# A change to a kernel

A Trainium2 kernel in raw Bass. Each change is traced through the code before it is run; then its result is given, and at the end why.

## The reference

~~~python
import numpy as np
import jax
import jax.numpy as jnp
def _softmax(x, axis=-1):
    return jax.nn.softmax(x, axis=axis)
def _gelu(x):
    return jax.nn.gelu(x, approximate=True)
def _silu(x):
    return jax.nn.silu(x)
def _sigmoid(x):
    return jax.nn.sigmoid(x)
def _layernorm(x, axis=-1, eps=1e-05):
    m = jnp.mean(x, axis=axis, keepdims=True)
    v = jnp.var(x, axis=axis, keepdims=True)
    return (x - m) / jnp.sqrt(v + eps)
def _scatter_add(tgt, idx, src, axis=0):
    return tgt.at[idx].add(src)
def _segment_sum(src, seg, n):
    return jax.ops.segment_sum(src, seg, n)
kernel_name = 'mk_seq_preln_d1_jaxref_r4_3fe075'
def setup_inputs(seed: int=0):
    np.random.seed(seed)
    _w = jnp.asarray
    def _L0_attn_setup():
        import math
        import jax, jax.numpy as jnp
        import numpy as np
        HIDDEN = 256
        NUM_HEADS = 16
        NUM_QUERIES = 2
        NUM_Q_HEADS = NUM_HEADS * NUM_QUERIES
        HEAD_DIM = 64
        Q_DIM = NUM_Q_HEADS * HEAD_DIM
        KV_DIM = NUM_HEADS * HEAD_DIM
        BATCH, SEQ = (4, 256)
        def _alibi_slopes(num_heads: int) -> np.ndarray:
            closest_pow2 = 2 ** int(math.floor(math.log2(num_heads)))
            base = 2.0 ** (-2.0 ** (-(math.log2(closest_pow2) - 3)))
            powers = np.arange(1, closest_pow2 + 1, dtype=np.float32)
            slopes = base ** powers
            if closest_pow2 != num_heads:
                extra_base = 2.0 ** (-2.0 ** (-(math.log2(2 * closest_pow2) - 3)))
                extra_powers = np.arange(1, 2 * (num_heads - closest_pow2) + 1, 2, dtype=np.float32)
                slopes = np.concatenate([slopes, extra_base ** extra_powers])
            return slopes[:num_heads].astype(np.float32)
        ALIBI_SLOPES = jnp.asarray(_alibi_slopes(NUM_Q_HEADS))
        key = jax.random.key(seed)
        k1, k2, k3 = jax.random.split(key, 3)
        inputs = jax.random.normal(k1, (BATCH, SEQ, HIDDEN), dtype=jnp.float32)
        W_qkv = jax.random.normal(k2, (HIDDEN, Q_DIM + 2 * KV_DIM), dtype=jnp.float32) * (1.0 / math.sqrt(HIDDEN))
        W_out = jax.random.normal(k3, (Q_DIM, HIDDEN), dtype=jnp.float32) * (1.0 / math.sqrt(Q_DIM))
        return {'inputs': inputs, 'W_qkv': W_qkv, 'W_out': W_out}
    _L0_attn_in = _L0_attn_setup()
    def _L0_ffn_setup():
        import jax, jax.numpy as jnp
        import numpy as np
        D_MODEL, D_FF, RANK = (256, 1024, 64)
        B, S = (4, 1024)
        key = jax.random.key(seed)
        ks = jax.random.split(key, 7)
        return {'x': jax.random.normal(ks[0], (B, S, D_MODEL), dtype=jnp.float32), 'U1': jax.random.normal(ks[1], (D_MODEL, RANK), dtype=jnp.float32) * 0.02, 'V1': jax.random.normal(ks[2], (RANK, D_FF), dtype=jnp.float32) * 0.02, 'b1': jnp.zeros((D_FF,), dtype=jnp.float32), 'U2': jax.random.normal(ks[3], (D_FF, RANK), dtype=jnp.float32) * 0.02, 'V2': jax.random.normal(ks[4], (RANK, D_MODEL), dtype=jnp.float32) * 0.02, 'b2': jnp.zeros((D_MODEL,), dtype=jnp.float32)}
    _L0_ffn_in = _L0_ffn_setup()
    _d = {'L0_attn_inputs': _L0_attn_in['inputs'], 'L0_attn_W_qkv': _L0_attn_in['W_qkv'], 'L0_attn_W_out': _L0_attn_in['W_out'], 'L0_ffn_U1': _L0_ffn_in['U1'], 'L0_ffn_V1': _L0_ffn_in['V1'], 'L0_ffn_b1': _L0_ffn_in['b1'], 'L0_ffn_U2': _L0_ffn_in['U2'], 'L0_ffn_V2': _L0_ffn_in['V2'], 'L0_ffn_b2': _L0_ffn_in['b2']}
    _x0 = _d['L0_attn_inputs']
    _d['L0_attn_inputs'] = jax.random.normal(jax.random.fold_in(jax.random.key(seed), 1), (16, 512, 256), dtype=_x0.dtype)
    del _x0
    return _d
def reference(L0_attn_inputs, L0_attn_W_qkv, L0_attn_W_out, L0_ffn_U1, L0_ffn_V1, L0_ffn_b1, L0_ffn_U2, L0_ffn_V2, L0_ffn_b2):
    def _L0_attn_ref(inputs, W_qkv, W_out):
        import math
        import jax, jax.numpy as jnp
        import numpy as np
        HIDDEN = 256
        NUM_HEADS = 16
        NUM_QUERIES = 2
        NUM_Q_HEADS = NUM_HEADS * NUM_QUERIES
        HEAD_DIM = 64
        Q_DIM = NUM_Q_HEADS * HEAD_DIM
        KV_DIM = NUM_HEADS * HEAD_DIM
        BATCH, SEQ = (4, 256)
        def _alibi_slopes(num_heads: int) -> np.ndarray:
            closest_pow2 = 2 ** int(math.floor(math.log2(num_heads)))
            base = 2.0 ** (-2.0 ** (-(math.log2(closest_pow2) - 3)))
            powers = np.arange(1, closest_pow2 + 1, dtype=np.float32)
            slopes = base ** powers
            if closest_pow2 != num_heads:
                extra_base = 2.0 ** (-2.0 ** (-(math.log2(2 * closest_pow2) - 3)))
                extra_powers = np.arange(1, 2 * (num_heads - closest_pow2) + 1, 2, dtype=np.float32)
                slopes = np.concatenate([slopes, extra_base ** extra_powers])
            return slopes[:num_heads].astype(np.float32)
        ALIBI_SLOPES = jnp.asarray(_alibi_slopes(NUM_Q_HEADS))
        B, S, _ = inputs.shape
        qkv = inputs @ W_qkv
        q = qkv[..., :Q_DIM].reshape(B, S, NUM_Q_HEADS, HEAD_DIM).transpose(0, 2, 1, 3)
        k = qkv[..., Q_DIM:Q_DIM + KV_DIM].reshape(B, S, NUM_HEADS, HEAD_DIM).transpose(0, 2, 1, 3)
        v = qkv[..., Q_DIM + KV_DIM:].reshape(B, S, NUM_HEADS, HEAD_DIM).transpose(0, 2, 1, 3)
        k = jnp.repeat(k, NUM_QUERIES, axis=1)
        v = jnp.repeat(v, NUM_QUERIES, axis=1)
        pos = jnp.arange(S)
        rel = (pos[None, :] - pos[:, None]).astype(jnp.float32)
        bias = ALIBI_SLOPES[:, None, None] * rel[None, :, :]
        scores = jnp.einsum('bhqd,bhkd->bhqk', q, k) / math.sqrt(HEAD_DIM)
        scores = scores + bias[None]
        causal = pos[:, None] >= pos[None, :]
        scores = jnp.where(causal[None, None], scores, -jnp.inf)
        attn = jax.nn.softmax(scores, axis=-1)
        out = jnp.einsum('bhqk,bhkd->bhqd', attn, v)
        out = out.transpose(0, 2, 1, 3).reshape(B, S, Q_DIM)
        return out @ W_out
    def _L0_ffn_ref(x, U1, V1, b1, U2, V2, b2):
        import jax, jax.numpy as jnp
        import numpy as np
        D_MODEL, D_FF, RANK = (256, 1024, 64)
        B, S = (4, 1024)
        P = jnp.einsum('bsd,dr->bsr', x, U1)
        H = jax.nn.gelu(jnp.einsum('bsr,rf->bsf', P, V1) + b1)
        Q = jnp.einsum('bsf,fr->bsr', H, U2)
        return jnp.einsum('bsr,rd->bsd', Q, V2) + b2
    x = L0_attn_inputs
    x = x + _L0_attn_ref(_layernorm(x, axis=-1), L0_attn_W_qkv, L0_attn_W_out)
    x = x + _L0_ffn_ref(_layernorm(x, axis=-1), L0_ffn_U1, L0_ffn_V1, L0_ffn_b1, L0_ffn_U2, L0_ffn_V2, L0_ffn_b2)
    return x
_drawn_inputs = setup_inputs
def setup_inputs(seed=0):
    import zlib
    import numpy as np
    out = dict(_drawn_inputs(seed))
    spreads = {'L0_ffn_b1': (0.0, 0.8), 'L0_ffn_b2': (0.0, 0.8)}
    factors = {'L0_ffn_U1': 8.0, 'L0_ffn_V1': 8.0, 'L0_ffn_U2': 8.0, 'L0_ffn_V2': 8.0}
    for name, (base, spread) in spreads.items():
        noise = np.random.default_rng([zlib.crc32(name.encode()), seed]).standard_normal(out[name].shape)
        drawn = base * np.exp(spread * noise) if base else spread * noise
        out[name] = jnp.asarray(drawn.astype(out[name].dtype))
    for name, factor in factors.items():
        out[name] = (out[name] * factor).astype(out[name].dtype)
    return out
~~~

## The kernel

This version passes the check below. Parts that the changes do not touch are left out, as marked.

~~~python
from contextlib import ExitStack
import concourse.bass as bass
from concourse import mybir
F32 = mybir.dt.float32
F16 = mybir.dt.float16
BF16 = mybir.dt.bfloat16
ALU = mybir.AluOpType
ACT = mybir.ActivationFunctionType
P = 128
D = 256
DC = D // P
S = 512
T = S // P
HD = 64
KV = 16
QD = 2 * KV * HD
KD = KV * HD
FF = 1024
FC = FF // P
RANK = 64
RING = 8
SEG = 5
AUG = 10
AUG0, MAX0 = 64, 96
ATT = 7
EPS = 1e-5
W_SCALE, WO_SCALE, FFN_SCALE = 16.0, 32.0, 8.0
Q_OUT = 1.0 / (W_SCALE * 8.0)
KV_OUT = 1.0 / W_SCALE
SCORE_BLOCKS = [[(0, 0, 0, 512)], [(1, 0, 0, 512)],
                [(0, 1, 0, 384), (0, 3, 384, 128)], [(1, 1, 0, 384), (1, 3, 384, 128)],
                [(0, 2, 0, 256), (1, 2, 256, 256)]]
P_AT = {(h, kt): (n, off) for n, blocks in enumerate(SCORE_BLOCKS) for h, kt, off, _ in blocks}
MAX_BLOCKS = [[(0, 3, 0)], [(0, 2, 0), (0, 0, 384)], [(0, 1, 0), (1, 1, 256)],
              [(1, 3, 0)], [(1, 2, 0), (1, 0, 384)]]
K_DMAS, Q_DMAS = 6, 4
MAX_SEG, K_SEG, V_SEG, O_SEG = 2, 0, 4, 4
OUT_RING, OUT_GROUP, OUT_LAG, OUT_SEG = 8, 4, 12, 4
X_LOAD = 1
ST1_AT = {(4 + t, 2): t for t in range(T)}
AG1_AT = {(4 + t, 3): t for t in range(T)}
VE1_AT, RS1_AT, NMR1_AT = (7, 4), (8, 2), (8, 4)
LN1_AT = {(9 + t, 3): t for t in range(T)}
RSTD2_AT = {(9 + t, 0): t for t in range(T)}
LN2_AT = {(9 + t, 2): t for t in range(T)}
LN2_T_AT = {(9 + t, 3): t for t in range(T)}
U1_AT = {(9 + t, 4): t for t in range(T)}
H_PAIRS = {(13, 1): 0, (15, 1): 1, (1, 1): 2, (3, 1): 3}
SPLIT_PAIRS = {(13, 2): 0, (15, 2): 1, (1, 2): 2, (3, 2): 3}
U2_PAIRS = {(14, 3): 0, (0, 3): 1, (2, 3): 2, (4, 3): 3}
END_H_PAIRS = {(13, 1): 0, (14, 1): 1, (15, 1): 2, (0, 1): 3}
END_SPLIT_PAIRS = {(13, 2): 0, (14, 2): 1, (15, 2): 2, (0, 2): 3}
END_U2_PAIRS = {(14, 3): 0, (15, 3): 1, (0, 3): 2, (1, 3): 3}
QF_AT, Y_AT, STORE_AT = (5, 0), (5, 3), 5
X_PAIRS = {(15, 3): 0, (15, 4): 1}
def before(s, n, lag):
    return divmod(SEG * s + n - lag, SEG)
def q_segment(s):
    return 2 if s % 2 else 1
def q_lag(s):
    return 1
def k_lag(s):
    return 1
def v_lag(s):
    return 1 if s >= 8 else 0
SKIP_BANK = (6, 7)
def projection_order():
# ... lines 68 to 95 left out
BANKS = 3
PROJ = {use: k % BANKS for k, use in enumerate(projection_order())}
MULTIPLES = (1, 2, 4, 8, 16, 32, 64, 80, 128, 192)
FREE = 1
FIRST, MID, LAST, TAIL = "first", "mid", "last", "tail"
def steps(mode):
    return range(STORE_AT + 1) if mode == TAIL else range(KV)
class Count:
    def __init__(self, i, regs=None, times=1, plus=0):
        self.i, self.regs, self.times, self.plus = i, regs, times, plus
    def __add__(self, n):
        return Count(self.i, self.regs, self.times, self.plus + n)
    __radd__ = __add__
    def __sub__(self, n):
        return self + -n
    def __mul__(self, n):
        return Count(self.i, self.regs, self.times * n, self.plus * n)
    __rmul__ = __mul__
    def __gt__(self, n):
        return bool(self.regs) or self.value() > n
    def value(self):
        return self.i * self.times + self.plus
def out_use(s):
    return (s - OUT_LAG) % KV // OUT_GROUP, (s - OUT_LAG) % KV % OUT_GROUP
def out_before(i, s):
    kv = s - ATT - 1
    return 16 * i + (kv - OUT_RING) // OUT_GROUP * OUT_GROUP + OUT_GROUP
def out_in(mode, s):
    return mode in (FIRST, MID) if s >= OUT_LAG else mode in (MID, LAST)
def in_stage(mode, s, lag):
    return s >= lag if mode == FIRST else s < lag if mode == LAST else mode == MID
def layer(nc, x, w_qkv, w_out, u1, v1, b1, u2, v2, b2, k_aug, q_aug, ident_d, ident_b_d, causal_d, out):
    B = x.shape[0]
    ctx = ExitStack()
    with ctx:
        def sb(name, shape, dt):
            return ctx.enter_context(nc.sbuf_tensor(name, shape, dt))
        def psum(name):
            return ctx.enter_context(nc.psum_tensor(name, [P, 512], F32))
        def sem(name):
            return ctx.enter_context(nc.semaphore(name))
# ... lines 137 to 144 left out
        ident = sb("ident", [P, P], F32)
        ident_b = sb("ident_bf16", [P, P], BF16)
        causal = sb("causal", [P, S], BF16)
        nhalf = sb("nhalf", [P, T], F32)
        qab = sb("q_operands", [P, 2, RING, 2, S], F16)
# ... lines 150 to 155 left out
        v_lo = sb("v_lo", [P, T, KV, HD], F16)
        p_f = sb("p_f32", [P, 3, 512], F32)
        p_hi = sb("p_hi", [P, 2, SEG, 512], F16)
        p_lo = sb("p_lo", [P, 2, SEG, 512], F16)
# ... lines 160 to 191 left out
        proj_bank = [psum(f"proj{b}") for b in range(BANKS)]
        w_in = [sem(f"w_in{n}") for n in range(4)]
        ident_in, const_in, split_hi, split_done, set_done = sem("ident_in"), sem("const_in"), sem("split_hi"), sem("split_done"), sem("set_done")
        zeroed, qaug_in, x_in, k_rows = sem("zeroed"), sem("qaug_in"), sem("x_in"), sem("k_rows_set")
        xres_in, y_out = [sem(f"xres_in{t}") for t in range(T)], sem("y_out")
        qdup_in = [sem(f"qdup_in{r}") for r in range(RING)]
        kdup_in = [sem(f"kdup_in{r}") for r in range(RING // 2)]
        kaug_in = [sem(f"kaug_in{r}") for r in range(RING // 2)]
        m_in = [sem("m_in0"), sem("m_in1")]
        ot_in = [sem("ot_in0"), sem("ot_in1")]
        pe_scores, pe_max, pe_av, pe_m = sem("pe_scores"), sem("pe_max"), sem("pe_av"), sem("pe_m")
        pe_ln1, pe_ln2, pe_q, pe_k, pe_v = sem("pe_ln1"), sem("pe_ln2"), sem("pe_q"), sem("pe_k"), sem("pe_v")
        pe_op, pe_pp, pe_h, pe_u2, pe_y = sem("pe_op"), sem("pe_pp"), sem("pe_h"), sem("pe_u2"), sem("pe_y")
        hi_q, hi_k, hi_v, hi_o, hi_m = sem("hi_q"), sem("hi_k"), sem("hi_v"), sem("hi_o"), sem("hi_m")
        hi_ln1, hi_ln2, hi_pp, hi_qf = sem("hi_ln1"), sem("hi_ln2"), sem("hi_pp"), sem("hi_qf")
        exp_done, hi_p, lo_p = sem("exp_done"), sem("hi_p"), sem("lo_p")
        gelu_done, hi_h, lo_h = sem("gelu_done"), sem("hi_h"), sem("lo_h")
        u_acc = sem("ffn_q_sum_done")
        max_done, lo_q, lo_k, lo_v, lo_o, lo_m = sem("max_done"), sem("lo_q"), sem("lo_k"), sem("lo_v"), sem("lo_o"), sem("lo_m")
        lo_ln1, lo_ln2, lo_pp, lo_qf = sem("lo_ln1"), sem("lo_ln2"), sem("lo_pp"), sem("lo_qf")
        recip_done, o_done, y_done, b2_done = sem("recip_done"), sem("o_done"), sem("y_done"), sem("b2_done")
        st1, ag1, ve1, rs1, xn_done = sem("ln1_stats"), sem("ln1_aggr"), sem("ln1_veps"), sem("ln1_rstd"), sem("ln1_done")
        nm1 = sem("ln1_neg_mean_rstd")
        acc_done, st2, ag2, ve2, rs2, x2n_done = sem("acc_done"), sem("ln2_stats"), sem("ln2_aggr"), sem("ln2_veps"), sem("ln2_rstd"), sem("ln2_done")
        gate = sem("gate")
        block = ctx.enter_context(nc.Block())
        def at(count):
            if not isinstance(count, Count):
                return count
            if not count.regs:
                return count.value()
            if not count.plus:
                return count.regs[count.times]
            count.regs["eng"].reg_add(count.regs["target"], count.regs[count.times], count.plus)
            return count.regs["target"]
        def max_place(s, n):
            return max_bank[(SEG * s + n) % 2], 2
        def iterations(name, eng, body):
            body(Count(0), FIRST)
            for i in range(1, B):
                body(Count(i), MID)
            body(Count(B), LAST)
            body(Count(B + 1), TAIL)
        def ffn_batch(i, s):
            return i - 1 if s >= 8 else i - 2
        def ffn_in(i, s):
            return 0 <= ffn_batch(i, s).value() < B
        def at_end(f):
            return f.value() == B - 1
        def h_pairs(i, s):
            return {} if not ffn_in(i, s) else END_H_PAIRS if at_end(ffn_batch(i, s)) else H_PAIRS
        def split_pairs(i, s):
            return {} if not ffn_in(i, s) else END_SPLIT_PAIRS if at_end(ffn_batch(i, s)) else SPLIT_PAIRS
        def u2_pairs(i, s):
            return {} if not ffn_in(i, s) else END_U2_PAIRS if at_end(ffn_batch(i, s)) else U2_PAIRS
        def h_place(f, c):
            return max_bank[c % 2] if at_end(f) else proj_bank[PROJ["h", c]]
        def u_place(f, pair):
            return score_bank[pair % 2] if at_end(f) else proj_bank[PROJ["u", pair]]
        def out_place(mode, s):
            if mode == LAST and s >= OUT_LAG - T:
                return (max_bank + score_bank)[out_use(s)[1]]
            return proj_bank[PROJ["out", s]]
        def x_src(b):
            return x[b].rearrange("(t p) d -> p t d", p=P)
        @block.sync
        def _(sp):
# ... lines 259 to 275 left out
            sp.dma_start(small[:, 1792:1792 + DC * RANK].rearrange("p (c r) -> p c r", r=RANK),
                         u1.rearrange("(c p) r -> p c r", p=P)).then_inc(w_in[3], 16)
            sp.dma_start(causal[:, :], causal_d).then_inc(const_in, 16)
            sp.dma_start(ident_b[:, :], ident_b_d).then_inc(const_in, 16)
            sp.dma_start(b1c[:, :], b1).then_inc(const_in, 16)
            sp.dma_start(b2b[:, :], b2.rearrange("(o d) -> o d", o=1).to_broadcast([P, D])).then_inc(const_in, 16)
# ... lines 282 to 284 left out
            def body(i, mode):
                for s in steps(mode):
                    g = i * KV + s
                    if mode in (FIRST, MID):
                        if s % 2 == 1:
                            r0 = (s - 1) % RING
                            if SEG * (i * KV + s - 7) > 0:
                                sp.wait_ge(pe_scores, at(SEG * (i * KV + s - 7)))
                            sp.dma_start(kb[AUG0:AUG0 + AUG, r0:r0 + 2, :],
                                         k_aug[:, s - 1:s + 1, :]).then_inc(kaug_in[r0 // 2], 16)
                            sp.wait_ge(hi_k, at(i * (KV // 2) + (s + 1) // 2))
                            for j in range(2):
                                mine = ks[0][j * HD:(j + 1) * HD, :]
                                sp.dma_start(kb[0:HD, r0 + j, :], mine).then_inc(kdup_in[r0 // 2], 16)
                                sp.dma_start(ka[HD:P, r0 + j, :], mine).then_inc(kdup_in[r0 // 2], 16)
                            sp.wait_ge(lo_k, at(i * (KV // 2) + (s + 1) // 2))
                            for j in range(2):
                                sp.dma_start(ka[0:HD, r0 + j, :], ks[1][j * HD:(j + 1) * HD, :]).then_inc(kdup_in[r0 // 2], 16)
                    if in_stage(mode, s, ATT + 2):
                        slot, kv = (s - 1) % 2, (s - ATT - 2) % KV
                        sp.wait_ge(lo_o, at(g - ATT - 1))
                        sp.sem_inc(gate, 1)
                        sp.dma_start_transpose(ot[:, kv % OUT_RING, :, :].rearrange("p a (t q) -> p (a t) q", q=P),
                                               o_hl[:, slot, :, :].rearrange("p a q -> p (a q)")).then_inc(ot_in[slot], 16)
                    if s % 4 == 2 and in_stage(mode, s, 6):
                        gr = i * 4 + (s - 6) // 4
                        sp.wait_ge(lo_m, at(gr + 1))
                        r0 = (s - 6) % RING
                        for part in range(2):
                            sp.dma_start(qb[MAX0 + part:MAX0 + part + 1, r0:r0 + 4, :, :].rearrange("o a b (t q) -> o (a b t) q", q=P),
                                         mt[part][:, :]).then_inc(m_in[(s - 6) // 4 % 2], 16)
                    if mode in (FIRST, MID):
                        r = s % RING
                        if s % 2 == 0 and SEG * (i * KV + s - 7) > 0:
                            sp.wait_ge(pe_scores, at(SEG * (i * KV + s - 7)))
                            sp.sem_inc(gate, 1)
                        sp.wait_ge(hi_q, at(g + 1))
                        for h in range(2):
                            mine = qs[0][h * HD:(h + 1) * HD, s % 2, :]
                            sp.dma_start(qab[0:HD, :, r, h, :], mine.unsqueeze(1).to_broadcast([HD, 2, S])).then_inc(qdup_in[r], 16)
                        sp.wait_ge(lo_q, at(g + 1))
                        for h in range(2):
                            sp.dma_start(qa[HD:P, r, h, :], qs[1][h * HD:(h + 1) * HD, s % 2, :]).then_inc(qdup_in[r], 16)
                    if s in range(OUT_LAG - 2, OUT_LAG + 2) and mode in (FIRST, MID):
                        t = s - (OUT_LAG - 2)
                        if 16 * i + t - 3 > 0:
                            sp.wait_ge(acc_done, at(16 * i + t - 3))
                        sp.dma_start(xacc[:, t, :], x_src(i.value())[:, t, :]).then_inc(xres_in[t], 16)
                    if s == X_LOAD and mode in (FIRST, MID):
                        sp.wait_ge(pe_ln1, at(2 * (i + 1)))
                        sp.dma_start(xt[:, :, :], x_src((i + 1).value() % B)).then_inc(x_in, 16)
                    if s == STORE_AT and ffn_in(i, s):
                        done = ffn_batch(i, s)
                        sp.wait_ge(y_done, at(2 * (done + 1) + FREE))
                        sp.dma_start(out[done.value()].rearrange("(t p) d -> p t d", p=P), x2[:, :, :]).then_inc(y_out, 16)
# ... lines 340 to 343 left out
        def _(pe):
# ... lines 345 to 347 left out
            pe.sem_inc(pe_y, FREE)
            def mm(out_ap, lhs, rhs, start, stop):
                return nc.tensor.matmul(out_ap, lhs, rhs, start=start, stop=stop, skip_group_check=True)
            def split_mm(out_ap, lhs, rhs, first=True, last=True):
                mm(out_ap, lhs[1], rhs[0], first, False)
                mm(out_ap, lhs[0], rhs[1], False, False)
                return mm(out_ap, lhs[0], rhs[0], False, last)
            pe.wait_ge(ident_in, 16)
            def transpose_x(b, pair):
                bank = proj_bank[PROJ["x", pair]]
                if pair == 0:
                    pe.wait_ge(xn_done, at(T * (b + 1)))
                for c in range(DC):
                    for t in range(2):
                        col = (c * 2 + t) * P
                        last = nc.tensor.transpose(bank[:, col:col + P], xt[:, 2 * pair + t, c * P:(c + 1) * P], ident[:, :])
                last.then_inc(pe_ln1, 1)
# ... lines 365 to 368 left out
            def body(i, mode):
                def next_proj(use, semaphore, count):
                    b = PROJ[use]
                    if b in proj_free:
                        read, times = proj_free[b]
                        pe.wait_ge(read, at(times))
                    proj_free[b] = (semaphore, count)
                    return proj_bank[b]
                def scores(s, n):
                    a = i * KV + s - ATT
                    r = (s - ATT) % RING
                    if n == 0:
                        if (s - ATT) % 4 == 0:
                            q4 = (s - ATT) // 4
                            pe.wait_ge(m_in[q4 % 2], at(32 * (2 * i + q4 // 2 + 1)))
                    if SEG * a + n - 1 > 0:
                        pe.wait_ge(exp_done, at(SEG * a + n - 1))
                    bank = score_bank[(SEG * s + n) % 2]
                    for h, kt, off, width in SCORE_BLOCKS[n]:
                        keys = slice(kt * P, (kt + 1) * P)
                        o = bank[:, off:off + width]
                        mm(o, ka[:, r, keys], qa[:, r, h, kt * P:S], True, False)
                        mm(o[:, 0:P], causal[:, S - P:S], ident_b[:, :], False, False)
                        last = mm(o, kb[:, r, keys], qb[:, r, h, kt * P:S], False, True)
                    last.then_inc(pe_scores, 1)
                def max_scores(s, n):
                    g = i * KV + s - 2
                    r = (s - 2) % RING
                    if n == 0:
                        use = 2 * i + (s - 2) // RING + 1
                        pe.wait_ge(qdup_in[r], at(Q_DMAS * 16 * use))
                        if s % 2 == 0:
                            pe.wait_ge(kdup_in[r // 2], at(K_DMAS * 16 * use))
                            pe.wait_ge(kaug_in[r // 2], at(16 * use))
                    bank, back = max_place(s, n)
                    if SEG * g + n + 1 - back > 0:
                        pe.wait_ge(max_done, at(SEG * g + n + 1 - back))
                    for h, qt, off in MAX_BLOCKS[n]:
                        width = (qt + 1) * P
                        last = mm(bank[:, off:off + width], qb[0:MAX0, r, h, qt * P:(qt + 1) * P],
                                  kb[0:MAX0, r, 0:width], True, True)
                    last.then_inc(pe_max, 1)
                def transpose_max(s):
                    gr = i * 4 + (s - 6) // 4
                    bank = next_proj(("max", s), lo_m, gr + 1)
                    pe.wait_ge(max_done, at(4 * SEG * (gr + 1)))
                    nc.tensor.transpose(bank[0:8 * T, 0:P], mcol[:, (s - 6) // 4 % 2, :, :].rearrange("p c t -> p (c t)"),
                                        ident[:, :]).then_inc(pe_m, 1)
                def attend(s, h):
                    a = i * KV + s - ATT - 1
                    kv, slot = (s - ATT - 1) % KV, (s - 1) % 2
                    if h == 0:
                        pe.wait_ge(lo_p, at(SEG * (a + 1)))
                        if kv % 8 == 0:
                            pe.wait_ge(lo_v, at(i * 8 + (4 if kv == 0 else 0)))
                    if 2 * a + h > 0:
                        pe.wait_ge(o_done, at(2 * a + h))
                    first = True
                    for qt in range(T):
                        for kt in range(qt + 1):
                            n, off = P_AT[h, kt]
                            cols = slice(off + (qt - kt) * P, off + (qt - kt + 1) * P)
                            o = o_bank[:, qt * (HD + 1):(qt + 1) * (HD + 1)]
                            mm(o, p_lo[:, slot, n, cols], v_hi[:, kt, kv, :], kt == 0, False)
                            mm(o[:, 0:HD], p_hi[:, slot, n, cols], v_lo[:, kt, kv, :], False, False)
                            last = mm(o, p_hi[:, slot, n, cols], v_hi[:, kt, kv, :], False, kt == qt)
                    last.then_inc(pe_av, 1)
                def project(bank, col, semaphore):
                    for c in range(DC):
                        last = split_mm(bank[:, :], [w[:, c, col:col + P] for w in wqkv],
                                        [v[:, c, :] for v in xnt], c == 0, c == DC - 1)
                    last.then_inc(semaphore, 1)
                def project_v(s):
                    t, half = s % 8, s // 8
                    bank = next_proj(("v", s), lo_v, i * 8 + half * 4 + t + 1)
                    col = QD + KD + half * 512
                    for c in range(DC):
                        last = split_mm(bank[:, :], [v[:, c, t * P:(t + 1) * P] for v in xnt],
                                        [w[:, c, col:col + 512] for w in wqkv], c == 0, c == DC - 1)
                    last.then_inc(pe_v, 1)
                def project_out(s):
                    group, t = out_use(s)
                    bank = next_proj(("out", s), acc_done, 16 * i + s - OUT_LAG + 1)
                    if t == 0:
                        for slot in range(2):
                            pe.wait_ge(ot_in[slot], at(16 * (8 * i + (s - OUT_LAG) // 2 + 2)))
                    for k in range(OUT_GROUP):
                        kv = OUT_GROUP * group + k
                        last = split_mm(bank[:, 0:D], [ot[:, kv % OUT_RING, part, t * P:(t + 1) * P] for part in range(2)],
                                        [w[:, kv, :] for w in wo], k == 0, k == OUT_GROUP - 1)
                    last.then_inc(pe_op, 1)
                def project_out_end():
                    pe.wait_ge(max_done, SEG * KV * B)
                    pe.wait_ge(exp_done, SEG * KV * B)
                    pe.wait_ge(ot_in[0], 16 * 8 * B)
                    pe.wait_ge(ot_in[1], 16 * (8 * B - 1))
# ... lines 465 to 474 left out
                def transpose_x2(t):
                    u = (i - 1) * 4 + t
                    bank = next_proj(("ln2", t), lo_ln2, u + 1)
                    pe.wait_ge(x2n_done, at(u + 1))
                    for c in range(DC):
                        last = nc.tensor.transpose(bank[:, c * P:(c + 1) * P], x2n[:, c * P:(c + 1) * P], ident[:, :])
                    last.then_inc(pe_ln2, 1)
                def ffn_p(t):
                    u = (i - 1) * 4 + t
                    bank = next_proj(("p", t), lo_pp, u + 1)
                    pe.wait_ge(lo_ln2, at(u + 1))
                    for c in range(DC):
                        last = split_mm(bank[0:RANK, 0:P], [w[:, c, :] for w in u1s],
                                        [v[:, c, :] for v in x2nt], c == 0, c == DC - 1)
                    last.then_inc(pe_pp, 1)
                def ffn_h(f, pair):
                    for c in (2 * pair, 2 * pair + 1):
# ... lines 492 to 501 left out
                        mm(bank[:, :], v1s[1][:, c * P:(c + 1) * P], pp[:, :], True, False)
                        mm(bank[:, :], v1s[0][:, c * P:(c + 1) * P], pp[:, :], False, True).then_inc(pe_h, 1)
                def ffn_u2(f, pair):
                    if at_end(f):
# ... lines 506 to 512 left out
                    for c in (2 * pair, 2 * pair + 1):
                        pe.wait_ge(hi_h, at(f * FC + c + 1))
                        mm(bank[:, :], u2s[:, c, :], h_hi[:, c % 2, :], c % 2 == 0, False)
                        pe.wait_ge(lo_h, at(f * FC + c + 1 + FREE))
                        mm(bank[:, :], u2s[:, c, :], h_lo[:, c % 2, :], False, c % 2 == 1).then_inc(pe_u2, 1)
                def ffn_y(f, pair):
                    bank = next_proj(("y", pair), y_done, 2 * f + pair + 1 + FREE)
                    if pair == 0:
                        pe.wait_ge(lo_qf, at(f + 1 + FREE))
                    for t in range(2):
                        tok = slice((2 * pair + t) * P, (2 * pair + t + 1) * P)
                        last = split_mm(bank[:, t * D:(t + 1) * D], [qf_hi[:, tok], qf_lo[:, tok]],
                                        [v[:, :] for v in v2s])
                    last.then_inc(pe_y, 1)
                for s in steps(mode):
# ... lines 528 to 534 left out
                    for n in range(SEG):
# ... lines 536 to 539 left out
                        if n == MAX_SEG and s % 4 == 2 and in_stage(mode, s, 6):
                            transpose_max(s)
                        if in_stage(mode, s, 2):
                            max_scores(s, n)
                        if (s, n) in X_PAIRS and mode in (FIRST, MID):
# ... lines 545 to 554 left out
                        if n == q_segment(s) and mode in (FIRST, MID):
                            if s == 0:
                                pe.wait_ge(lo_ln1, at(2 * (i + 1)))
                            project(next_proj(("q", s), lo_q, i * KV + s + 1), s * P, pe_q)
                        if n in (1, 3) and in_stage(mode, s, ATT + 1):
                            attend(s, n // 2)
                        if (s, n) in LN2_T_AT and mode != FIRST:
# ... lines 562 to 573 left out
        def _(act):
            def copy(out_ap, in_ap, scale=1.0):
                return nc.scalar.activation(out_ap, in_ap, ACT.Copy, scale=scale)
# ... lines 577 to 580 left out
            def high_x(b, pair):
                act.wait_ge(pe_ln1, at(2 * b + pair + 1))
                copy(xnt[0][:, :, pair * 256:(pair + 1) * 256],
                     proj_bank[PROJ["x", pair]][:, :].rearrange("p (c q) -> p c q", c=DC)).then_inc(hi_ln1, 1)
# ... lines 585 to 596 left out
                 FFN_SCALE).then_inc(split_hi, 1)
            act.wait_ge(const_in, 64)
            def body(i, mode):
                def proj(*use):
                    return proj_bank[PROJ[use]]
                def exponentiate(s, n):
                    count = SEG * (i * KV + s - ATT) + n
                    act.wait_ge(pe_scores, at(count + 1))
                    back = 2 if s == 0 and n < 2 else 3
                    if count - back + 1 > 0:
                        act.wait_ge(lo_p, at(count - back + 1))
                    k = SEG * s + n
                    nc.scalar.activation(p_f[:, k % 3, :], score_bank[k % 2][:, :], ACT.Exp).then_inc(exp_done, 1)
                def high_p(s, n):
                    a = i * KV + s - ATT
                    act.wait_ge(exp_done, at(SEG * a + n + 1))
                    if n == 0:
                        if 2 * (a - 1) > 0:
                            act.wait_ge(pe_av, at(2 * (a - 1)))
                    k = (SEG * s + n) % (SEG * KV)
                    copy(p_hi[:, s % 2, n, :], p_f[:, k % 3, :]).then_inc(hi_p, 1)
                def high_k(s):
                    act.wait_ge(pe_k, at(i * (KV // 2) + (s + 1) // 2))
                    landed = K_DMAS * 16 * (2 * i + (s - 3) // RING + 1)
                    if landed > 0:
                        act.wait_ge(kdup_in[(s - 3) % RING // 2], at(landed))
                    copy(ks[0][:, :], proj("k", s)[:, :], KV_OUT).then_inc(hi_k, 1)
                def high_q(s):
                    g = i * KV + s
                    act.wait_ge(pe_q, at(g + 1))
                    landed = Q_DMAS * 16 * (2 * i + (s - 2) // RING + 1)
                    if landed > 0:
                        act.wait_ge(qdup_in[(s - 2) % RING], at(landed))
                    copy(qs[0][:, s % 2, :], proj("q", s)[:, :], Q_OUT).then_inc(hi_q, 1)
                for s in steps(mode):
                    g = i * KV + s
                    if mode == FIRST and s == ATT:
                        act.wait_ge(set_done, 1)
                    for n in range(SEG):
                        if n == q_segment(s) + 1 and mode in (FIRST, MID):
                            high_q(s)
                        if n > 0 and in_stage(mode, s, ATT):
                            high_p(s, n - 1)
                        if n == 0 and in_stage(mode, s, ATT + 1):
                            if s > 0:
                                high_p(s - 1, SEG - 1)
                            else:
                                a = i * KV - ATT - 1
                                act.wait_ge(exp_done, at(SEG * (a + 1)))
                                copy(p_hi[:, 1, SEG - 1, :], p_f[:, (SEG * KV - 1) % 3, :]).then_inc(hi_p, 1)
                        if in_stage(mode, s, ATT):
                            exponentiate(s, n)
                        if n == MAX_SEG and s % 4 == 2 and in_stage(mode, s, 6):
                            gr = i * 4 + (s - 6) // 4
                            act.wait_ge(pe_m, at(gr + 1))
                            q4 = (s - 6) // 4 - 1
                            if 32 * (2 * i + q4 // 2 + 1) > 0:
                                act.wait_ge(m_in[q4 % 2], at(32 * (2 * i + q4 // 2 + 1)))
                            copy(mt[0][:, :], proj("max", s)[0:8 * T, 0:P], -1.0).then_inc(hi_m, 1)
                        if n == O_SEG and in_stage(mode, s, ATT + 1):
                            a, slot = g - ATT - 1, s % 2
                            landed = 16 * (8 * i + (s - ATT - 1) // 2)
                            if landed > 0:
                                act.wait_ge(ot_in[slot], at(landed))
# ... lines 661 to 695 left out
                        if n == V_SEG and s % 8 < 4 and mode in (FIRST, MID):
                            t, half = s % 8, s // 8
                            act.wait_ge(pe_v, at(i * 8 + half * 4 + t + 1))
                            if 2 * (i * KV + (0 if half else -8)) > 0:
                                act.wait_ge(pe_av, at(2 * (i * KV + (0 if half else -8))))
                            copy(v_hi[:, t, half * 8:(half + 1) * 8, 0:HD],
                                 proj("v", s)[:, :].rearrange("p (k d) -> p k d", d=HD), KV_OUT).then_inc(hi_v, 1)
# ... lines 703 to 710 left out
        def _(dve):
            def low(out_ap, bank, high, scale):
                return nc.vector.scalar_tensor_tensor(out=out_ap, in0=bank, scalar=scale, in1=high,
                                                      op0=ALU.mult, op1=ALU.subtract)
# ... lines 715 to 754 left out
            def low_x(b, pair):
                dve.wait_ge(hi_ln1, at(2 * b + pair + 1))
                cols = slice(pair * 256, (pair + 1) * 256)
                low(xnt[1][:, :, cols], proj_bank[PROJ["x", pair]][:, :].rearrange("p (c q) -> p c q", c=DC),
                    xnt[0][:, :, cols], 1.0).then_inc(lo_ln1, 1)
# ... lines 760 to 762 left out
            def body(i, mode):
                def proj(*use):
                    return proj_bank[PROJ[use]]
# ... lines 766 to 779 left out
                def add_out(to, s, of):
                    t = out_use(s)[1]
                    nc.vector.scalar_tensor_tensor(out=to[:, t, :], in0=out_place(mode, s)[:, 0:D], scalar=1.0 / WO_SCALE,
                                                   in1=of[:, t, :], op0=ALU.mult, op1=ALU.add).then_inc(acc_done, 1)
                def residual(s):
                    group, t = out_use(s)
                    dve.wait_ge(pe_op, at(16 * i + s - OUT_LAG + 1))
                    if group == 0:
                        dve.wait_ge(xres_in[t], at(16 * (i + 1)))
                        add_out(xacc, s, xacc)
                    elif group < KV // OUT_GROUP - 1:
                        add_out(xacc, s, xacc)
                    else:
                        if t == 0:
                            dve.wait_ge(y_out, at(16 * (i - 1) + FREE))
                        add_out(x2, s, xacc)
                def statistics(s):
                    t = out_use(s)[1]
                    u = (i - 1) * 4 + t
                    dve.wait_ge(acc_done, at(16 * i + s - OUT_LAG + 1))
                    nc.vector.bn_stats(bst2[:, t, :], x2[:, t, :]).then_inc(st2, 1)
                    dve.wait_ge(st2, at(u + 1))
                    dve.sem_inc(gate, 1)
                    nc.vector.bn_aggr(agg2[:, t, :], bst2[:, t, :]).then_inc(ag2, 1)
                    dve.wait_ge(ag2, at(u + 1))
                    nc.vector.tensor_scalar(veps2[:, t:t + 1], agg2[:, t, 1:2], EPS, None, ALU.add).then_inc(ve2, 1)
                def normalise(s, h):
                    a = i * KV + s - ATT - 1
                    dve.wait_ge(pe_av, at(2 * a + h + 1))
                    o = o_bank[:, 0:T * (HD + 1)].rearrange("p (t c) -> p t c", t=T)
                    nc.vector.reciprocal(rden[:, h, :], o[:, :, HD]).then_inc(recip_done, 1)
                    if h == 0:
                        if a > 1:
                            dve.wait_ge(lo_o, at(a - 1))
                    dve.wait_ge(recip_done, at(2 * a + h + 1))
                    nc.vector.tensor_tensor(o_f[:, (s - ATT - 1) % 2, :, h * HD:(h + 1) * HD], o[:, :, 0:HD],
                                            rden[:, h, :].unsqueeze(2).to_broadcast([P, T, HD]),
                                            ALU.mult).then_inc(o_done, 1)
                for s in steps(mode):
                    g = i * KV + s
                    for n in range(SEG):
# ... lines 821 to 867 left out
                        if ffn_in(i, s):
# ... lines 869 to 881 left out
                            if (s, n) == Y_AT:
                                for pair in range(2):
# ... lines 884 to 887 left out
                                    nc.vector.scalar_tensor_tensor(out=rows, in0=proj("y", pair)[:, :].rearrange("p (t d) -> p t d", d=D),
                                                                   scalar=1.0 / FFN_SCALE, in1=rows, op0=ALU.mult,
                                                                   op1=ALU.add).then_inc(y_done, 1)
                        if n in (1, 3) and in_stage(mode, s, ATT + 1):
                            normalise(s, n // 2)
                        if (s, n) in u2_pairs(i, s):
                            f, pair = ffn_batch(i, s), u2_pairs(i, s)[s, n]
                            dve.wait_ge(pe_u2, at(f * FC + 2 * pair + 2))
                            if pair == 0:
                                dve.wait_ge(lo_qf, at(f + FREE))
                                nc.vector.tensor_copy(q_sum[:, :], u_place(f, 0)[:, :]).then_inc(u_acc, 1)
                            else:
                                dve.wait_ge(u_acc, at(f * 4 + pair))
                                nc.vector.tensor_tensor(q_sum[:, :], u_place(f, pair)[:, :], q_sum[:, :],
# ... lines 902 to 927 left out
            iterations("dve", dve, body)
        @block.gpsimd
        def _(pool):
            pool.sem_inc(lo_h, FREE)
            pool.wait_ge(split_done, 1)
            def power1(b):
                pool.wait_ge(ve1, at(b + 1))
                nc.gpsimd.tensor_tensor(rstd[:, :], veps[:, :], nhalf[:, :], ALU.pow).then_inc(rs1, 1)
            power1(0)
            pool.wait_ge(rs1, 1)
            nc.gpsimd.memset(kb[HD:P, :, :].bitcast(F32), 0.0).then_inc(k_rows, 1)
            pool.wait_ge(k_rows, 1)
            nc.gpsimd.memset(kb[MAX0:MAX0 + 2, :, :], 1.0).then_inc(k_rows, 1)
            pool.wait_ge(k_rows, 2)
            pool.wait_ge(split_done, 3)
            nc.gpsimd.memset(qb[HD:P, :, :, :].bitcast(F32), 0.0).then_inc(zeroed, 1)
            pool.wait_ge(zeroed, 1)
            def body(i, mode):
                def low_p(count, slot, n, k):
                    pool.wait_ge(hi_p, at(count + 1))
                    nc.gpsimd.tensor_tensor(p_lo[:, slot, n, :], p_f[:, k % 3, :], p_hi[:, slot, n, :],
                                            ALU.subtract).then_inc(lo_p, 1)
                for s in steps(mode):
                    for n in range(SEG):
                        if n > 0 and in_stage(mode, s, ATT):
                            low_p(SEG * (i * KV + s - ATT) + n - 1, s % 2, n - 1, SEG * s + n - 1)
                        if n == 0 and in_stage(mode, s, ATT + 1):
                            low_p(SEG * (i * KV + s - ATT) - 1, (s - 1) % 2, SEG - 1, (SEG * s - 1) % (SEG * KV))
                        if n == 0 and in_stage(mode, s, ATT + 2):
                            slot = (s - ATT - 2) % 2
                            pool.wait_ge(hi_o, at(i * KV + s - ATT - 1))
                            nc.gpsimd.tensor_tensor(o_hl[:, slot, 1, :], o_f[:, slot, :, :].rearrange("p t c -> p (t c)"),
                                                    o_hl[:, slot, 0, :], ALU.subtract).then_inc(lo_o, 1)
                        if (s, n) == RS1_AT and mode in (FIRST, MID):
                            power1(i + 1)
                        if mode != FIRST:
                            if (s, n) in RSTD2_AT:
                                t = RSTD2_AT[s, n]
                                pool.wait_ge(ve2, at((i - 1) * 4 + t + 1))
                                nc.gpsimd.tensor_tensor(rstd2[:, t:t + 1], veps2[:, t:t + 1], nhalf[:, 0:1],
                                                        ALU.pow).then_inc(rs2, 1)
                            if before(s, n, 1) in LN2_AT:
                                t = LN2_AT[before(s, n, 1)]
                                pool.wait_ge(x2n_done, at((i - 1) * 4 + t + 1))
                                nc.gpsimd.tensor_tensor(x2[:, t, :], x2[:, t, :], b2b[:, :], ALU.add).then_inc(b2_done, 1)
                        if (s, n) in split_pairs(i, s):
                            f, pair = ffn_batch(i, s), split_pairs(i, s)[s, n]
                            for c in (2 * pair, 2 * pair + 1):
                                    pool.wait_ge(hi_h, at(f * FC + c + 1))
                                    nc.gpsimd.tensor_tensor(h_lo[:, c % 2, :], h_f[:, c % 2, :], h_hi[:, c % 2, :],
                                                            ALU.subtract).then_inc(lo_h, 1)
            pool.wait_ge(const_in, 64)
            iterations("pool", pool, body)
_NAMES = ["L0_attn_inputs", "L0_attn_W_qkv", "L0_attn_W_out", "L0_ffn_U1", "L0_ffn_V1", "L0_ffn_b1",
          "L0_ffn_U2", "L0_ffn_V2", "L0_ffn_b2"]
def constants():
# ... lines 984 to 991 left out
    for _ in range(3):
# ... lines 993 to 997 left out
    for h in range(2):
        rows = [parts[0][h::2], np.broadcast_to(-s1[h::2, None], (KV, S)), parts[1][h::2],
                np.broadcast_to(-s2[h::2, None], (KV, S)), parts[2][h::2]]
        for j, row in enumerate(rows):
            k_aug[5 * h + j] = row.astype(np.float16)
            q_aug[5 * h + j, :, h, :] = (pos if j in (1, 3) else np.ones(S)).astype(np.float16)
    ident = np.eye(P, dtype=np.float32)
    causal = np.zeros((P, S), np.float32)
    causal[:, S - P:] = np.where(np.arange(P)[None, :] > np.arange(P)[:, None], np.float32(-1e30), np.float32(0))
    return k_aug, q_aug.reshape(AUG, RING * 2 * S), ident, causal
def kernel(**inputs):
    import ml_dtypes
# ... lines 1010 to 1012 left out
    from concourse.bass_utils import run_bass_kernel_spmd as _run
    nc = _bacc.Bacc("TRN2", target_bir_lowering=False, num_devices=1)
    arrays, args = {}, []
    k_aug, q_aug, ident, causal = constants()
    consts = {"k_aug": k_aug, "q_aug": q_aug, "ident": ident, "ident_b": ident.astype(ml_dtypes.bfloat16), "causal": causal.astype(ml_dtypes.bfloat16)}
    for name, a in [(n, inputs[n]) for n in _NAMES] + list(consts.items()):
        if name == "L0_ffn_b1":
# ... lines 1020 to 1022 left out
        args.append(nc.dram_tensor(f"in_{name}", a.shape, _mybir.dt.from_np(a.dtype), kind="ExternalInput").ap())
    out = nc.dram_tensor("out_0", inputs["L0_attn_inputs"].shape, F32, kind="ExternalOutput").ap()
# ... lines 1025 to 1028 left out
~~~

## The check

Each version is built for the chip and then run in the instruction-level simulator with its race detector on. The run must end, and the outputs must be finite and agree with the reference within bounds. A version can fail by a data race, a semaphore race, a deadlock, NaN or inf, wrong values, a read of memory that it has not written, or a refusal by the build. The simulator fills memory that was never written with NaN and refuses most reads of bytes that still belong to an earlier tile.

## Change 1, to the kernel above

~~~diff
--- before.py
+++ after.py
@@ -31,6 +31,8 @@
                 [(0, 1, 0, 384), (0, 3, 384, 128)], [(1, 1, 0, 384), (1, 3, 384, 128)],
                 [(0, 2, 0, 256), (1, 2, 256, 256)]]
 P_AT = {(h, kt): (n, off) for n, blocks in enumerate(SCORE_BLOCKS) for h, kt, off, _ in blocks}
+STEEP = 1
+DIAGONAL = [[off for _, _, off, _ in blocks] for blocks in SCORE_BLOCKS]
 MAX_BLOCKS = [[(0, 3, 0)], [(0, 2, 0), (0, 0, 384)], [(0, 1, 0), (1, 1, 256)],
               [(1, 3, 0)], [(1, 2, 0), (1, 0, 384)]]
 K_DMAS, Q_DMAS = 6, 4
@@ -204,7 +206,7 @@
         pe_op, pe_pp, pe_h, pe_u2, pe_y = sem("pe_op"), sem("pe_pp"), sem("pe_h"), sem("pe_u2"), sem("pe_y")
         hi_q, hi_k, hi_v, hi_o, hi_m = sem("hi_q"), sem("hi_k"), sem("hi_v"), sem("hi_o"), sem("hi_m")
         hi_ln1, hi_ln2, hi_pp, hi_qf = sem("hi_ln1"), sem("hi_ln2"), sem("hi_pp"), sem("hi_qf")
-        exp_done, hi_p, lo_p = sem("exp_done"), sem("hi_p"), sem("lo_p")
+        exp_done, masked, hi_p, lo_p = sem("exp_done"), sem("masked"), sem("hi_p"), sem("lo_p")
         gelu_done, hi_h, lo_h = sem("gelu_done"), sem("hi_h"), sem("lo_h")
         u_acc = sem("ffn_q_sum_done")
         max_done, lo_q, lo_k, lo_v, lo_o, lo_m = sem("max_done"), sem("lo_q"), sem("lo_k"), sem("lo_v"), sem("lo_o"), sem("lo_m")
@@ -388,7 +390,8 @@
                         keys = slice(kt * P, (kt + 1) * P)
                         o = bank[:, off:off + width]
                         mm(o, ka[:, r, keys], qa[:, r, h, kt * P:S], True, False)
-                        mm(o[:, 0:P], causal[:, S - P:S], ident_b[:, :], False, False)
+                        if (s - ATT) % KV < STEEP:
+                            mm(o[:, 0:P], causal[:, S - P:S], ident_b[:, :], False, False)
                         last = mm(o, kb[:, r, keys], qb[:, r, h, kt * P:S], False, True)
                     last.then_inc(pe_scores, 1)
                 def max_scores(s, n):
@@ -609,7 +612,7 @@
                     nc.scalar.activation(p_f[:, k % 3, :], score_bank[k % 2][:, :], ACT.Exp).then_inc(exp_done, 1)
                 def high_p(s, n):
                     a = i * KV + s - ATT
-                    act.wait_ge(exp_done, at(SEG * a + n + 1))
+                    act.wait_ge(masked, at(SEG * a + n + 1))
                     if n == 0:
                         if 2 * (a - 1) > 0:
                             act.wait_ge(pe_av, at(2 * (a - 1)))
@@ -642,7 +645,7 @@
                                 high_p(s - 1, SEG - 1)
                             else:
                                 a = i * KV - ATT - 1
-                                act.wait_ge(exp_done, at(SEG * (a + 1)))
+                                act.wait_ge(masked, at(SEG * (a + 1)))
                                 copy(p_hi[:, 1, SEG - 1, :], p_f[:, (SEG * KV - 1) % 3, :]).then_inc(hi_p, 1)
                         if in_stage(mode, s, ATT):
                             exponentiate(s, n)
@@ -943,12 +946,26 @@
             nc.gpsimd.memset(qb[HD:P, :, :, :].bitcast(F32), 0.0).then_inc(zeroed, 1)
             pool.wait_ge(zeroed, 1)
             def body(i, mode):
+                def mask(s, n):
+                    pool.wait_ge(exp_done, at(SEG * (i * KV + s - ATT) + n + 1))
+                    place = p_f[:, (SEG * s + n) % 3, :]
+                    starts = DIAGONAL[n]
+                    if len(starts) == 1:
+                        diagonal, pattern = place[:, 0:P], [[1, P]]
+                    else:
+                        step = starts[1]
+                        both = place.rearrange("p (b q) -> p b q", q=P)
+                        diagonal, pattern = both[:, 0:step // P + 1:step // P, :], [[0, 2], [1, P]]
+                    nc.gpsimd.affine_select(diagonal, diagonal, pattern, ALU.is_ge, 0.0, base=0,
+                                            channel_multiplier=-1).then_inc(masked, 1)
                 def low_p(count, slot, n, k):
                     pool.wait_ge(hi_p, at(count + 1))
                     nc.gpsimd.tensor_tensor(p_lo[:, slot, n, :], p_f[:, k % 3, :], p_hi[:, slot, n, :],
                                             ALU.subtract).then_inc(lo_p, 1)
                 for s in steps(mode):
                     for n in range(SEG):
+                        if in_stage(mode, s, ATT):
+                            mask(s, n)
                         if n > 0 and in_stage(mode, s, ATT):
                             low_p(SEG * (i * KV + s - ATT) + n - 1, s % 2, n - 1, SEG * s + n - 1)
                         if n == 0 and in_stage(mode, s, ATT + 1):
~~~

### Trace

1. The diff, hunk by hunk.
- Constants: `STEEP = 1`; `DIAGONAL` = the `off` values of each `SCORE_BLOCKS` entry: [0], [0], [0,384], [0,384], [0,256].
- Semaphores: a new `masked`.
- PE `scores`: the causal matmul into `o[:, 0:P]` of the score bank is kept only for `(s - ATT) % KV < 1`.
- ACT `high_p`, and its copy at the `s == 0` wrap: the wait moves from `exp_done` to `masked`, same counts.
- Pool: `mask(s, n)`, an in-place `affine_select` on `p_f[:, (SEG*s+n)%3, :]`, issued first in each (s, n) of the attention stage.

2. Direction of the mask. `mm(o, ka[:, r, keys], qa[...])` puts keys on partitions and queries on columns, starting at query kt*P, so the first 128 columns of each block are the diagonal. The removed matmul gives out[m, n] = causal[n, m], which is -1e30 where m > n, key after query. The new condition is 0 + (-1)*partition + column >= 0, which keeps column >= partition and fills 0.0 elsewhere. Both zero exactly key > query.

3. Columns covered. n=0,1: `place[:, 0:P]`, pattern `[[1, P]]`. n=2,3: step 384, `both[:, 0:4:3, :]` gives 128-blocks 0 and 3, columns 0..127 and 384..511. n=4: step 256, `both[:, 0:3:2, :]` gives blocks 0 and 2. The pattern `[[0, 2], [1, P]]` adds nothing for the block index and restarts the column, which matches 2x128 elements. No diagonal block is missed.

4. Operand legality. `p_f` is fp32 in SBUF, and Pool may access it; partitions come from dim 0, and later dims are steps within a row. Output and input are the same elements in the same order. Whether the builder accepts these arguments by position is not shown; the Trainium skill does not say. No PSUM is touched.

5. Can exp overflow before the mask removes it? The ALiBi slopes are 2^(-0.25k), k = 1..32: 0.841, 0.707, 0.595, 0.5, and so on. The largest distance inside a diagonal block is 127. Head 0 would reach 106.8 and head 1 89.8, both above about 88.7, where fp32 exp overflows. Both are q heads of kv 0, since `parts[0][h::2]` pairs them at index 0. kv 0 is a = s - 7 ≡ 0 mod 16, exactly the head that keeps the -1e30 matmul. kv 1 has 0.595*127 = 75.5.

6. What is added to 75.5? Layer-normed x times W/16 gives q and k entries near unit variance, so q·k/8 is near unit variance. If the subtracted maximum is over causal keys only (the `maxima` lines are left out), it is at least the query's own score at zero bias, so the exponent is at most 75.5 plus the difference of two unit-scale scores. About 3,000 pairs lie near the corner over batches and blocks, so that difference peaks near 5: about 81, exp near 1e35, finite. If the maximum covered all keys, the exponent would be at most about 0. An overflow needs a difference of 13. Finite values are then replaced by 0.0 in fp32 before the fp16 `copy` to `p_hi`. Closed.

7. PSUM accumulation with the middle matmul gone. The first `mm` has start=True over all of `o`; the last has start=False and stop=True over the same `o`, so every column is overwritten and then added to. In a two-block bank the second start=True clears the bits of the first group after that group finished, and no data.

8. Same place in `p_f`? `exponentiate` writes k%3 with k = SEG*s+n, and `mask` computes the same. First trip s=7, n=0: k=35, slot 2. Wrap: s=15, n=4 is 79, slot 1; s=0, n=0 is slot 0. The wrap copy reads `(SEG * KV - 1) % 3` = 1, and its wait `masked >= SEG*(a+1)` with a = i*KV-8 counts the mask of that last segment (s=15, n=4). Last trip, LAST s=6, n=4: k=34, slot 1, read by `high_p(6, 4)` at s=7. In LAST, masks run for s<7 and exps for s<7; in TAIL `in_stage` is false for both.

9. Reads and overwrites. `mask` waits for `exp_done` count+1, so exp wrote the whole place. `high_p` waits for `masked` count+1, which follows that exp. `low_p` waits for `hi_p` count+1, which follows the mask. The Trainium skill warns that successive Pool instructions are no barrier between Q7 cores; here the read of the masked bytes goes through the chain masked, hi_p, with a wait. The next write of the slot is exp k+3, waiting for `lo_p >= count - 2`, i.e. segment count-3 finished. At the wrap, k=0 uses slot 0, last used by 78, which is count-2, and `back = 2` waits for it. For k=1, slot 1 was used by 79, again count-2. For k=2, slot 2 was used by 77, which is at least three back. Ordered.

10. Semaphore `masked` has a single incrementing engine and monotone waits. `exp_done` now has a new waiter, Pool, which is harmless. The printed names give about 95 semaphores, under the 256 on the core, of which some are reserved.

11. Does Pool now block too early? At (s, n) it waits for exp(count) before `low_p(count-1)`. ACT, before exp(count), needs `masked` for count-1, issued one segment earlier, and `lo_p` through count-3, or count-2 at the wrap. Pool issued `low_p(count-2)` in segment n-1. No cycle. The PE side needs `exp_done >= count - 1`, also earlier.

12. `attend(s, 0)` at n=1 waits for `lo_p >= SEG*(a+1)`, whose last piece is Pool's at (s, 0), now behind mask(s, 0) and therefore scores(s, 0). The call site of `scores` is among the left-out lines; its per-n signature and bank index put it in segment (s, 0), ahead of attend at n=1. The wait is satisfiable.

13. A sharper question: `lo_o` for head s-9 sits at Pool (s, 0), now behind mask(s, 0). Who needs it before scores(s, 0)? `project_out(12)` needs `ot_in` at 32 for both slots, i.e. head 3, whose `lo_o` is at Pool (12, 0). If PE issued it before scores(12, 0), there would be a cycle. The call is in left-out lines; the printed `OUT_SEG = 4` names segment 4, after scores(12, 0). SP at step 12 waits for `lo_o`, but the m_in needed by scores(s, 0), e.g. s=11, comes from step 10. ACT's `ot_in` wait at (s, 4) needs head s-10, SP step s-1. No cycle in the printed code.

14. Other Pool work delayed: `power1` at (8, 2) needs ve1 from (7, 4); `rstd2` at (9+t, 0) feeds LN2 at (9+t, 2); the b2 add is at (9+t, 3); the h_lo split at n=2 feeds U2 at n=3. None of them is needed by scores or exp of the same segment. `project_out_end` waits for all `exp_done` and the last `ot_in`; those need Pool (7, 0) and (8, 0) of LAST, where no mask is issued.

15. Weighing. The mask equals the old one, overflow is confined to the head that keeps the matmul, and the counts agree. The riskiest access is Pool's in-place write of `p_f` between exp and the fp16 copy, closed by `act.wait_ge(masked, ...)`. What remains is the unseen PE call order (steps 12 and 13) and the builder's acceptance of the instruction. Forecast: it passes.

Verdict before the run: it passes the check (chance of passing: 84 in 100).

### Result

The version passed the check. It also gave the right result on a Trainium2 chip.

## Why change 1 passed

A near version produced NaN or inf:

~~~text
NonfiniteError: dt.float32@scores1_set:[[512, 128], [1, 512]]_acted has 237 nonfinite elements, 0.36163330078125%
~~~

From that version to this one:

~~~diff
--- before.py
+++ after.py
@@ -32,4 +32,5 @@
                 [(0, 2, 0, 256), (1, 2, 256, 256)]]
 P_AT = {(h, kt): (n, off) for n, blocks in enumerate(SCORE_BLOCKS) for h, kt, off, _ in blocks}
+STEEP = 1
 DIAGONAL = [[off for _, _, off, _ in blocks] for blocks in SCORE_BLOCKS]
 MAX_BLOCKS = [[(0, 3, 0)], [(0, 2, 0), (0, 0, 384)], [(0, 1, 0), (1, 1, 256)],
@@ -390,4 +391,6 @@
                         o = bank[:, off:off + width]
                         mm(o, ka[:, r, keys], qa[:, r, h, kt * P:S], True, False)
+                        if (s - ATT) % KV < STEEP:
+                            mm(o[:, 0:P], causal[:, S - P:S], ident_b[:, :], False, False)
                         last = mm(o, kb[:, r, keys], qb[:, r, h, kt * P:S], False, True)
                     last.then_inc(pe_scores, 1)
~~~

The place most likely to break is the Exp itself. `nc.gpsimd.affine_select` writes 0.0 over keys later than the query only after `exponentiate` has stored its result, so it cannot stop the Exp overflowing. From the code, ALiBi over the largest in-block distance adds 0.8409·127 ≈ 106.8 for q head 0 and 0.7071·127 ≈ 89.8 for head 1. Both exceed fp32 exp's limit of about 88.7. Head 2 reaches 75.5.

Heads 0 and 1 share kv 0, and `if (s - ATT) % KV < STEEP:` keeps the -1e30 matmul there. For the other heads `act.wait_ge(masked, at(SEG * a + n + 1))` puts the select before the fp16 copy.

The near version lacks `STEEP` and that matmul. Its message names nonfinite elements in an activated `scores1_set` of 128x512, likely `score_bank[1]`. The first exponentiated segment, s=7, n=0, has (35) % 2 = 1 and holds head 0's diagonal. Bias alone passes 88.7 from distance 106 up, which is 22+21+...+1 = 253 pairs, close to the reported 237 once the scores and the subtracted maximum shift the edge. The deciding rule, fp32 exp's range against the slopes, comes from the code and the message.

The trace in hindsight. The forecast was right, and step 5 decided it.

Step 14 is false: "those need Pool (7, 0) and (8, 0) of LAST, where no mask is issued". The wait on `ot_in[0]` needs `lo_o` from Pool (7, 0); `ot_in[1]` at 8B - 1 needs (6, 0). The final Exp at (6, 4) follows `high_p(6, 3)`, which waits for the mask of (6, 3). No cycle follows.

Step 6 left open which maximum is subtracted; the near version's overflow shows it does not bound the masked scores. Its score spread was an estimate. Steps 12 to 14 rested on left-out calls, and step 4 left the builder's acceptance open. The pass settles both for this version.

To carry over. When a mask moves from before an Exp to after it, compute the largest unmasked exponent per head against fp32's limit of about 88.7, and check that every head above it keeps the earlier mask.
